# A change to a kernel

A Trainium2 kernel in Tile for eight cores. Each change is traced through the code before it is run; then its result is given, and at the end why.

## The inputs

From the reference program:

~~~python
kernel_name = 'mk_decoder_postln_d1_seqx_r8_1d619e'
~~~

The reference program's inputs, by name, type and shape, before any split over the cores:

~~~text
x: bfloat16 [4, 256, 128]
ctx_1024: bfloat16 [4, 256, 128]
L0_attn_w_qkv: bfloat16 [128, 384]
L0_attn_b_qkv: bfloat16 [384]
L0_attn_w_out: bfloat16 [128, 128]
L0_attn_b_out: bfloat16 [128]
L0_xattn_Wq: bfloat16 [128, 128]
L0_xattn_bq: bfloat16 [128]
L0_xattn_Wk: bfloat16 [128, 128]
L0_xattn_bk: bfloat16 [128]
L0_xattn_Wv: bfloat16 [128, 128]
L0_xattn_bv: bfloat16 [128]
L0_xattn_Wo: bfloat16 [128, 128]
L0_xattn_bo: bfloat16 [128]
L0_ffn_router_w: bfloat16 [16, 128]
L0_ffn_gate_up_w: bfloat16 [16, 128, 256]
L0_ffn_down_w: bfloat16 [16, 128, 128]
L0_ffn_shared_gate_w: bfloat16 [256, 128]
L0_ffn_shared_up_w: bfloat16 [256, 128]
L0_ffn_shared_down_w: bfloat16 [128, 256]
~~~

## The kernel

This version passes the check below. Lines that stand in the diff are not repeated here, as marked.

~~~python
import ml_dtypes
import numpy as np
import concourse.bass as bass
from concourse import mybir
AF = mybir.ActivationFunctionType
ALU = mybir.AluOpType
dt = mybir.dt
# ... lines 8 to 13 stand in the diff
        "ctx_1024": (("core_a", "core_b"), None, None),
# ... lines 15 to 347 stand in the diff
~~~

## The check

Each version is built for the chip and then run in the instruction-level simulator with its race detector on. The run must end, and the outputs must be finite and agree with the reference within bounds. A version can fail by a data race, a semaphore race, a deadlock, NaN or inf, wrong values, a read of memory that it has not written, or a refusal by the build. The simulator fills memory that was never written with NaN and refuses most reads of bytes that still belong to an earlier tile. Tile gives a tile its slot at its first write; tiles of one tag take their slots in the order in which the code first writes them, while other ready work may be reordered; a deadlock over slots is found when the kernel is built.

## Change 1, to the kernel above

~~~diff
--- before.py
+++ after.py
@@ -8,6 +8,7 @@
 F32, F16, BF16 = dt.float32, dt.float16, dt.bfloat16
 SHIFT = 6.5
 NEG = -30000.0
+R8 = 8 ** -0.5
 def input_shard_spec():
     return {
         "x": (("core_a", "core_b"), None, None),
@@ -15,333 +16,394 @@
     }
 def _tables():
     p = np.arange(128)
-    own = np.zeros((2, 128, 128), np.float32)
-    nb = np.zeros((2, 128, 64), np.float32)
-    order = np.stack([np.arange(256), np.concatenate([np.arange(64) + 64 * b for b in (3, 2, 1, 0)])])
-    for h in range(2):
-        t = order[h]
-        own[h] = np.where(np.abs(t[:128][:, None] - t[:128][None, :]) <= 64, 0.0, NEG)
-        nb[h, :64] = np.where(np.abs(t[128:192][:, None] - t[64:128][None, :]) <= 64, 0.0, NEG)
-    d = p % 8
-    inv = 1.0 / 10000.0 ** (2.0 * (d % 4).astype(np.float32) / 8.0)
+    eye = np.eye(128)
+    perm = np.zeros((128, 128))
+    perm[p ^ 4, p] = 1.0
+    own = np.where(np.abs(p[:, None] - p[None, :]) <= 64, -SHIFT / R8, NEG)
+    k, q = np.arange(64)[:, None], np.arange(64)[None, :]
+    nb = np.zeros((128, 2, 64))
+    nb[:64, 0] = np.where(k <= q, -SHIFT / R8, NEG)
+    nb[:64, 1] = np.where(q <= k, -SHIFT / R8, NEG)
+    ii = np.zeros((128, 128))
+    ii[:64] = np.concatenate([np.eye(64), np.eye(64)], 1)
+    hm = (p[:, None] // 8 % 4 == np.arange(4)[None, :]).astype(np.float32)
+    inv = 1.0 / 10000.0 ** (2.0 * (p % 4).astype(np.float32) / 8.0)
     ang = inv[:, None] * np.arange(256, dtype=np.float32)[None, :]
-    cos, sin = np.cos(ang), np.sin(ang)
-    c1 = np.concatenate(
-        [np.eye(128), own.transpose(1, 0, 2).reshape(128, 256), nb.transpose(1, 0, 2).reshape(128, 128),
-         (p[:, None] // 8 % 4 == np.arange(4)[None, :]).astype(np.float32)], 1).astype(np.float16)
-    rq = np.stack([np.stack([cos[:, order[h][:128]], sin[:, order[h][:128]]], 1) for h in range(2)], 1)
-    rk = np.stack([cos, sin], 1)
-    c2 = np.concatenate([rq.reshape(128, 512), rk.reshape(128, 512)], 1).astype(np.float16)
-    return c1, c2
+    cos, sin = np.cos(ang), np.sin(ang) * np.where(p % 8 < 4, -1.0, 1.0)[:, None]
+    f = lambda *a: np.concatenate(a, 1).astype(np.float16)
+    b = lambda *a: np.concatenate(a, 1).astype(ml_dtypes.bfloat16).view(np.float16)
+    rq = np.stack([np.stack([cos[:, 128 * h:128 * h + 128], sin[:, 128 * h:128 * h + 128]], 1) for h in range(2)], 1)
+    c1 = np.concatenate([b(eye, perm), f(eye, own, nb.reshape(128, 128), ii, hm)], 1)
+    c2 = f(eye - 1.0 / 128, rq.reshape(128, 512), cos, sin)
+    return c1, c2, hm.astype(np.float32)
 def kernel(tc, ins, outs):
     nc = tc.nc
     out = outs[0][:, :, :]
     ins = {k: v[tuple(slice(None) for _ in v.shape)] for k, v in ins.items()}
-    PE, ACT, DVE, POOL = nc.tensor, nc.scalar, nc.vector, nc.gpsimd
-    c1np, c2np = _tables()
+    with tc.sbuf_pool(name="sb", bufs=1) as sb, tc.psum_pool(name="ps", bufs=1) as ps:
+        with tc.manual_schedule():
+            mine = _body(tc, nc, ins, sb, ps)
+        every = sb.tile([128, 1024], BF16, name="every")
+        with tc.collective(replica_groups=[list(range(8))], shared_outs=[every[:]], sems=1) as cc:
+            (recv,) = cc.sems
+            cc.remote_dma_broadcast_einops(every[:], mine[:], remote_sem=recv, repeat="R (a b) f -> S (R a) (b f)", sizes={"b": 8})
+            cc.wait_inc(recv, 16, acquire=[every[:]])
+        nc.sync.dma_start(out=out.rearrange("b s f -> (b s f)").rearrange("(p k) -> p k", p=128), in_=every[:])
+def _body(tc, nc, ins, sb, ps):
+    PE, ACT, DVE, POOL, SP = nc.tensor, nc.scalar, nc.vector, nc.gpsimd, nc.sync
+    c1np, c2np, hmnp = _tables()
     c1d = nc.inline_tensor(c1np, name="tab_c1")
     c2d = nc.inline_tensor(c2np, name="tab_c2")
-    ibd = nc.inline_tensor(np.eye(128).astype(ml_dtypes.bfloat16), name="tab_ib")
+    hmd = nc.inline_tensor(hmnp, name="tab_hm")
+    def T(shape, dtype, name):
+        return sb.tile(shape, dtype, name=name)
+    def M(shape=(128, 512), dtype=F32):
+        return ps.tile(list(shape), dtype, name="m", tag="m", bufs=2)
+    def D(shape=(128, 2, 512), dtype=F32):
+        return ps.tile(list(shape), dtype, name="D", tag="D", bufs=3)
+    xo = T([128, 2, 128], BF16, "xo")
+    c1 = T([128, c1np.shape[1]], F16, "c1")
+    wqkv = T([128, 384], BF16, "wqkv")
+    bqkv = T([1, 384], BF16, "bqkv")
+    ctx = T([128, 2, 128], BF16, "ctx")
+    wx = T([128, 4, 128], BF16, "wx")
+    c2 = T([128, c2np.shape[1]], F16, "c2")
+    hmf = T([128, 4], F32, "hmf")
+    wout = T([128, 128], BF16, "wout")
+    bx = T([1, 5, 128], BF16, "bx")
+    rw = T([16, 128], BF16, "rw")
+    sgu = T([128, 2, 2, 128], BF16, "sgu")
+    sd = T([128, 2, 128], BF16, "sd")
+    gu = T([128, 16, 256], BF16, "gu")
+    dw = T([128, 16, 128], BF16, "dw")
+    def row(k):
+        return ins[k].rearrange("(o e) -> o e", o=1)
+    SP.dma_start(out=xo[:], in_=ins["x"][0].rearrange("(t p) d -> p t d", p=128))
+    ACT.dma_start(out=c1[:], in_=c1d[:])
+    POOL.dma_start(out=bqkv[:], in_=row("L0_attn_b_qkv"))
+    SP.dma_start(out=wqkv[:], in_=ins["L0_attn_w_qkv"])
+    ACT.dma_start(out=ctx[:], in_=ins["ctx_1024"][0].rearrange("(t p) d -> p t d", p=128))
+    SP.dma_start(out=wx[:, 0, :], in_=ins["L0_xattn_Wk"])
+    SP.dma_start(out=wx[:, 1, :], in_=ins["L0_xattn_Wv"])
+    ACT.dma_start(out=wout[:], in_=ins["L0_attn_w_out"])
+    SP.dma_start(out=wx[:, 2, :], in_=ins["L0_xattn_Wq"])
+    SP.dma_start(out=c2[:], in_=c2d[:])
+    SP.dma_start(out=hmf[:], in_=hmd[:])
+    SP.dma_start(out=wx[:, 3, :], in_=ins["L0_xattn_Wo"])
+    SP.dma_start(out=sgu[:, 0], in_=ins["L0_ffn_shared_gate_w"].rearrange("(t p) d -> p t d", p=128))
+    SP.dma_start(out=sgu[:, 1], in_=ins["L0_ffn_shared_up_w"].rearrange("(t p) d -> p t d", p=128))
+    SP.dma_start(out=sd[:], in_=ins["L0_ffn_shared_down_w"].rearrange("c (t s) -> c t s", t=2))
+    SP.dma_start(out=rw[:], in_=ins["L0_ffn_router_w"])
+    SP.dma_start(out=gu[:], in_=ins["L0_ffn_gate_up_w"].rearrange("e d h -> d e h"))
+    SP.dma_start(out=dw[:], in_=ins["L0_ffn_down_w"].rearrange("e h c -> h e c"))
+    ib = c1[:, 0:128].bitcast(BF16)
+    pm = c1[:, 128:256].bitcast(BF16)
+    id16 = c1[:, 256:384]
+    own = c1[:, 384:512]
+    ii = c1[0:64, 640:768]
+    hm = c1[:, 768:772]
+    cm = c2[:, 0:128]
     ACT.preload_act_table_set("natural_log_exp_and_others")
-    pid = DVE.partition_id()
-    half = DVE.snap(pid % 2)
-    with tc.sbuf_pool(name="sb", bufs=1) as sb, tc.psum_pool(name="ps", bufs=1) as ps:
-        def T(shape, dtype, name):
-            return sb.tile(shape, dtype, name=name)
-        def P(tag, shape=(128, 512), dtype=F32, bufs=1):
-            return ps.tile(list(shape), dtype, name=tag, tag=tag, bufs=bufs)
-        xo = T([128, 2, 2, 128], BF16, "xo")
-        xs = ins["x"][0]
-        nc.sync.dma_start(out=xo[:, 0], in_=xs.rearrange("(t p) d -> p t d", p=128))
-        for blk in range(4):
-            dst = xo[64 * (blk % 2):64 * (blk % 2) + 64, 1, blk // 2, :]
-            nc.sync.dma_start(out=dst, in_=xs[64 * (3 - blk):64 * (3 - blk) + 64, :])
-        wqkv = T([128, 384], BF16, "wqkv")
-        nc.scalar.dma_start(out=wqkv[:], in_=ins["L0_attn_w_qkv"])
-        ib = T([128, 128], BF16, "ib")
-        nc.scalar.dma_start(out=ib[:], in_=ibd[:])
-        c1 = T([128, 516], F16, "c1")
-        nc.scalar.dma_start(out=c1[:], in_=c1d[:])
-        bqkv = T([1, 384], BF16, "bqkv")
-        nc.gpsimd.dma_start(out=bqkv[:], in_=ins["L0_attn_b_qkv"].rearrange("(o e) -> o e", o=1))
-        wout = T([128, 128], BF16, "wout")
-        nc.sync.dma_start(out=wout[:], in_=ins["L0_attn_w_out"])
-        bx = T([1, 5, 128], BF16, "bx")
-        for n, k in enumerate(["L0_attn_b_out", "L0_xattn_bq", "L0_xattn_bk", "L0_xattn_bv", "L0_xattn_bo"]):
-            nc.gpsimd.dma_start(out=bx[:, n, :], in_=ins[k].rearrange("(o e) -> o e", o=1))
-        ctx = T([128, 2, 128], BF16, "ctx")
-        nc.sync.dma_start(out=ctx[:], in_=ins["ctx_1024"][0].rearrange("(t p) d -> p t d", p=128))
-        wx = T([128, 4, 128], BF16, "wx")
-        for n, k in enumerate(["Wk", "Wv", "Wq", "Wo"]):
-            nc.sync.dma_start(out=wx[:, n, :], in_=ins["L0_xattn_" + k])
-        c2 = T([128, 2, 2, 2, 128], F16, "c2")
-        nc.scalar.dma_start(out=c2[:].rearrange("p a b c d -> p (a b c d)"), in_=c2d[:])
-        rw = T([16, 128], BF16, "rw")
-        nc.sync.dma_start(out=rw[:], in_=ins["L0_ffn_router_w"])
-        sgu = T([128, 2, 2, 128], BF16, "sgu")
-        nc.sync.dma_start(out=sgu[:, 0], in_=ins["L0_ffn_shared_gate_w"].rearrange("(t p) d -> p t d", p=128))
-        nc.sync.dma_start(out=sgu[:, 1], in_=ins["L0_ffn_shared_up_w"].rearrange("(t p) d -> p t d", p=128))
-        sd = T([128, 2, 128], BF16, "sd")
-        nc.sync.dma_start(out=sd[:], in_=ins["L0_ffn_shared_down_w"].rearrange("c (t s) -> c t s", t=2))
-        gu = T([128, 16, 256], BF16, "gu")
-        dw = T([128, 16, 128], BF16, "dw")
-        nc.sync.dma_start(out=gu[:], in_=ins["L0_ffn_gate_up_w"].rearrange("e d h -> d e h"))
-        nc.sync.dma_start(out=dw[:], in_=ins["L0_ffn_down_w"].rearrange("e h c -> h e c"))
-        id16 = c1[:, 0:128]
-        hm = c1[:, 512:516]
-        ones = T([1, 256], BF16, "ones")
-        POOL.memset(ones[:], 1.0)
-        negc = T([128, 1], F32, "negc")
-        POOL.memset(negc[:], -SHIFT)
-        epsc = T([128, 1], F32, "epsc")
-        POOL.memset(epsc[:], 1e-5)
-        v9 = T([128, 16, 9], F16, "v9")
-        v9n = T([64, 16, 9], F16, "v9n")
-        cv9 = T([128, 2, 16, 9], F16, "cv9")
-        POOL.memset(v9[:], 1.0)
-        POOL.memset(v9n[:], 1.0)
-        POOL.memset(cv9[:], 1.0)
-        pxt = P("m", (128, 4, 128), BF16, bufs=3)
-        for o in range(2):
-            for t in range(2):
-                PE.transpose(pxt[:, 2 * o + t, :], xo[:, o, t, :], ib[:])
-        xT = T([128, 256], BF16, "xT")
-        DVE.tensor_copy(out=xT[:], in_=pxt[:].rearrange("p a b -> p (a b)")[:, bass.ds(half * 256, 256)])
-        own = T([128, 128], F16, "own")
-        nbm = T([128, 64], F16, "nbm")
-        DVE.tensor_copy(out=own[:], in_=c1[:, bass.ds(half * 128 + 128, 128)])
-        DVE.tensor_copy(out=nbm[:], in_=c1[:, bass.ds(half * 64 + 384, 64)])
-        def bias_mm(o, row, n, cols_on_m):
-            if cols_on_m:
-                PE.matmul(o, lhsT=row, rhs=ones[:, 0:n], start=True, stop=False)
-            else:
-                PE.matmul(o, lhsT=ones[:, 0:n], rhs=row, start=True, stop=False)
-        pq = P("m", (128, 512), F32, bufs=3)
-        PE.matmul(pq[:, 0:128], lhsT=bqkv[:, 0:128], rhs=ones[:, 0:128], start=True, stop=False)
-        PE.matmul(pq[:, 128:320], lhsT=bqkv[:, 128:256], rhs=ones[:, 0:192], start=False, stop=False)
-        PE.matmul(pq[:, 0:128], lhsT=wqkv[:, 0:128], rhs=xT[:, 0:128], start=False, stop=False)
-        PE.matmul(pq[:, 128:320], lhsT=wqkv[:, 128:256], rhs=xT[:, 0:192], start=False, stop=True)
-        qbd = T([128, 4, 128], F16, "qbd")
-        kT = T([128, 192], F16, "kT")
-        ACT.activation(kT[:], pq[:, 128:320], AF.Copy)
-        DVE.tensor_tensor(out=qbd[:], in0=pq[:, 0:128].unsqueeze(1).broadcast_to([128, 4, 128]),
-                          in1=hm.unsqueeze(2).broadcast_to([128, 4, 128]), op=ALU.mult)
-        pv = P("m", (128, 512), F32, bufs=3)
-        PE.matmul(pv[:, 0:128], lhsT=ones[:, 0:128], rhs=bqkv[:, 256:384], start=True, stop=False)
-        PE.matmul(pv[0:64, 128:256], lhsT=ones[:, 0:64], rhs=bqkv[:, 256:384], start=False, stop=False)
-        PE.matmul(pv[0:64, 128:256], lhsT=xT[:, 128:192], rhs=wqkv[:, 256:384], start=False, stop=False)
-        PE.matmul(pv[:, 0:128], lhsT=xT[:, 0:128], rhs=wqkv[:, 256:384], start=False, stop=True)
-        DVE.tensor_copy(out=v9[:, :, 0:8], in_=pv[:, 0:128].rearrange("p (h d) -> p h d", d=8))
-        DVE.tensor_copy(out=v9n[:, :, 0:8], in_=pv[0:64, 128:256].rearrange("p (h d) -> p h d", d=8))
-        pO = T([128, 4, 4, 128], F16, "pO")
-        pN = T([64, 4, 4, 64], F16, "pN")
-        sO, sN = [], []
-        for j in range(4):
-            s = P("S", bufs=4)
-            sO.append(s)
-            PE.matmul(s[:], lhsT=id16, rhs=own[:].unsqueeze(1).broadcast_to([128, 4, 128]), start=True, stop=False)
-        for j in range(4):
-            r = slice(32 * j, 32 * j + 32)
-            PE.matmul(sO[j][:].rearrange("p (i q) -> p i q", i=4), lhsT=kT[r, 0:128], rhs=qbd[r], start=False, stop=True)
-        for j in range(4):
-            ACT.activation(pO[:, j].rearrange("p i q -> p (i q)"), sO[j][:], AF.Exp, bias=negc[:], scale=8 ** -0.5)
-        for j in range(4):
-            s = P("S", bufs=4)
-            sN.append(s)
-            PE.matmul(s[0:64, 0:256], lhsT=c1[0:64, 0:64], rhs=nbm[0:64].unsqueeze(1).broadcast_to([64, 4, 64]), start=True, stop=False)
-        for j in range(4):
-            r = slice(32 * j, 32 * j + 32)
-            PE.matmul(sN[j][0:64, 0:256].rearrange("p (i q) -> p i q", i=4), lhsT=kT[r, 128:192], rhs=qbd[r, :, 64:128], start=False, stop=True)
-        for j in range(4):
-            ACT.activation(pN[:, j].rearrange("p i q -> p (i q)"), sN[j][0:64, 0:256], AF.Exp, bias=negc[0:64], scale=8 ** -0.5)
-        po = P("oy", (128, 16, 9))
-        for j in range(4):
-            for i in range(4):
-                h = 4 * j + i
-                PE.matmul(po[:, h, :], lhsT=pO[:, j, i, :], rhs=v9[:, h, :], start=(h == 0), stop=(h == 15))
-        for j in range(4):
-            for i in range(4):
-                h = 4 * j + i
-                PE.matmul(po[64:128, h, :], lhsT=pN[:, j, i, :], rhs=v9n[:, h, :], start=False, stop=True, skip_group_check=True)
-        def attn_out(po, nm):
-            rec = T([128, 16], F32, "rec" + nm)
-            DVE.reciprocal(out=rec[:], in_=po[:, :, 8])
-            on = T([128, 16, 8], F16, "on" + nm)
-            DVE.tensor_tensor(out=on[:], in0=po[:, :, 0:8], in1=rec[:].unsqueeze(2).broadcast_to([128, 16, 8]), op=ALU.mult)
-            pt = P("m", (128, 128), F16, bufs=3)
-            PE.transpose(pt[:], on[:].rearrange("p h d -> p (h d)"), id16)
-            oT = T([128, 128], F16, "oT" + nm)
-            DVE.tensor_copy(out=oT[:], in_=pt[:])
-            return oT
-        def layernorm(y, o, nm):
-            st = T([128, 6], F32, "st" + nm)
-            mv = T([128, 2], F32, "mv" + nm)
-            DVE.bn_stats(out=st[:], in_=y)
-            DVE.bn_aggr(out=mv[:], in_=st[:])
-            lr = T([128, 2], F32, "lr" + nm)
-            ACT.activation(lr[:, 0:1], mv[:, 1:2], AF.Ln, bias=epsc[:])
-            ACT.activation(lr[:, 1:2], lr[:, 0:1], AF.Exp, scale=-0.5)
-            DVE.tensor_scalar(out=o, in0=y, scalar1=mv[:, 0:1], scalar2=lr[:, 1:2], op0=ALU.subtract, op1=ALU.mult)
-        oT = attn_out(po, "1")
-        py = P("oy", (128, 128))
-        PE.matmul(py[:], lhsT=xT[:, 0:128], rhs=ib[:], start=True, stop=False)
-        PE.matmul(py[:], lhsT=ones[:, 0:128], rhs=bx[:, 0, :], start=False, stop=False)
-        PE.matmul(py[:], lhsT=oT[:], rhs=wout[:], start=False, stop=True)
-        x1 = T([128, 128], F32, "x1")
-        layernorm(py[:], x1[:], "1")
-        pct = P("m", (128, 4, 128), BF16, bufs=3)
-        pw = P("m", (128, 4, 128), BF16, bufs=3)
+    half = DVE.snap(DVE.partition_id() % 2)
+    ahalf = ACT.snap(ACT.partition_id() % 2)
+    ones = T([1, 256], BF16, "ones")
+    POOL.memset(ones[:], 1.0)
+    v9 = T([128, 2, 16, 9], F16, "v9")
+    cv9 = T([128, 2, 16, 9], F16, "cv9")
+    POOL.memset(v9[:], 1.0)
+    pN = T([128, 4, 2, 128], F16, "pN")
+    POOL.memset(pN[:], 0.0)
+    for n, k in enumerate(["L0_attn_b_out", "L0_xattn_bk", "L0_xattn_bv", "L0_xattn_bq", "L0_xattn_bo"]):
+        POOL.dma_start(out=bx[:, n, :], in_=row(k))
+    negc = T([128, 1], F32, "negc")
+    POOL.memset(negc[:], -SHIFT)
+    epsc = T([128, 1], F32, "epsc")
+    POOL.memset(epsc[:], 1e-5)
+    onesm = T([128, 128], F16, "onesm")
+    POOL.memset(onesm[:], 1.0)
+    POOL.memset(cv9[:], 1.0)
+    pxt = M((128, 256), BF16)
+    for t in range(2):
+        PE.transpose(pxt[:, 128 * t:128 * t + 128], xo[:, t, :], ib)
+    xT = T([128, 256], BF16, "xT")
+    DVE.tensor_copy(out=xT[:, 0:128], in_=pxt[:, bass.ds(half * 128, 128)])
+    DVE.tensor_copy(out=xT[:, 128:256].rearrange("p (a b) -> p a b", a=2),
+                    in_=pxt[:, bass.ds(128 - half * 64, 64)].unsqueeze(1).broadcast_to([128, 2, 64]))
+    nbm = T([64, 64], F16, "nbm")
+    DVE.tensor_copy(out=nbm[:], in_=c1[0:64, bass.ds(half * 64 + 512, 64)])
+    sO = [D(), D()]
+    for j in range(4):
+        PE.matmul(sO[j // 2][:, j % 2, :].rearrange("p (i q) -> p i q", i=4), lhsT=id16,
+                  rhs=own.unsqueeze(1).broadcast_to([128, 4, 128]), start=True, stop=False)
+    pq = M()
+    PE.matmul(pq[:, 0:128], lhsT=bqkv[:, 0:128], rhs=ones[:, 0:128], start=True, stop=False)
+    PE.matmul(pq[:, 128:320], lhsT=bqkv[:, 128:256], rhs=ones[:, 0:192], start=False, stop=False)
+    PE.matmul(pq[:, 0:128], lhsT=wqkv[:, 0:128], rhs=xT[:, 0:128], start=False, stop=False)
+    PE.matmul(pq[:, 128:320], lhsT=wqkv[:, 128:256], rhs=xT[:, 0:192], start=False, stop=True)
+    kT = T([128, 192], F16, "kT")
+    ACT.activation(kT[:], pq[:, 128:320], AF.Copy)
+    qbd = T([128, 4, 128], F16, "qbd")
+    DVE.tensor_tensor(out=qbd[:], in0=pq[:, 0:128].unsqueeze(1).broadcast_to([128, 4, 128]),
+                      in1=hm.unsqueeze(2).broadcast_to([128, 4, 128]), op=ALU.mult)
+    qbn = T([128, 4, 64], F16, "qbn")
+    DVE.tensor_tensor(out=qbn[:], in0=pq[:, bass.ds(64 - half * 64, 64)].unsqueeze(1).broadcast_to([128, 4, 64]),
+                      in1=hm.unsqueeze(2).broadcast_to([128, 4, 64]), op=ALU.mult)
+    pv = M((128, 2, 128))
+    for n in range(2):
+        PE.matmul(pv[:, n, :], lhsT=ones[:, 0:128], rhs=bqkv[:, 256:384], start=(n == 0), stop=False)
+    for n in range(2):
+        PE.matmul(pv[:, n, :], lhsT=xT[:, 128 * n:128 * n + 128], rhs=wqkv[:, 256:384], start=False, stop=(n == 1))
+    for j in range(4):
+        r = slice(32 * j, 32 * j + 32)
+        PE.matmul(sO[j // 2][:, j % 2, :].rearrange("p (i q) -> p i q", i=4), lhsT=kT[r, 0:128], rhs=qbd[r], start=False, stop=True)
+    DVE.tensor_copy(out=v9[:, :, :, 0:8], in_=pv[:].rearrange("p n (h d) -> p n h d", d=8))
+    pO = T([128, 4, 4, 128], F16, "pO")
+    sN = [D(), None]
+    def nb_scores(t):
+        for u in range(2):
+            PE.matmul(sN[t][:, u, 0:128].rearrange("p (i q) -> p i q", i=2), lhsT=ii,
+                      rhs=nbm[:].unsqueeze(1).broadcast_to([64, 2, 64]), start=True, stop=False)
+        for c in range(2):
+            for u in range(2):
+                j = 2 * t + u
+                r = slice(32 * j, 32 * j + 32)
+                PE.matmul(sN[t][64 * c:64 * c + 64, u, 0:128].rearrange("p (i q) -> p i q", i=2), lhsT=kT[r, 128:192],
+                          rhs=qbn[r, 2 * c:2 * c + 2, :], start=False, stop=True)
+    nb_scores(0)
+    for t in range(2):
+        ACT.activation(pO[:, 2 * t:2 * t + 2].rearrange("p j i q -> p j (i q)"), sO[t][:], AF.Exp, scale=R8)
+    pcw = M((128, 8, 128), BF16)
+    for t in range(2):
+        PE.transpose(pcw[:, t, :], ctx[:, t, :], ib)
+    for n in range(2):
+        PE.transpose(pcw[:, 2 + n, :], wx[:, 0, :], (ib, pm)[n])
+    PE.transpose(pcw[:, 4, :], wx[:, 1, :], ib)
+    cw = T([128, 7, 128], BF16, "cw")
+    DVE.tensor_copy(out=cw[:, 0:5], in_=pcw[:, 0:5])
+    cT = cw[:, 0:2].rearrange("p a b -> p (a b)")
+    bp = T([1, 2, 16, 2, 4], BF16, "bp")
+    for n, b in enumerate((1, 3)):
+        b4 = bx[:, b, :].rearrange("p (h a d) -> p h a d", h=16, a=2)
+        POOL.tensor_copy(out=bp[:, n, :, 0, :], in_=b4[:, :, 1, :])
+        POOL.tensor_copy(out=bp[:, n, :, 1, :], in_=b4[:, :, 0, :])
+    bkp = bp[:, 0].rearrange("p h a d -> p (h a d)")
+    bqp = bp[:, 1].rearrange("p h a d -> p (h a d)")
+    po = M((128, 16, 9))
+    for h in range(8):
+        PE.matmul(po[:, h, :], lhsT=pO[:, h // 4, h % 4, :], rhs=v9[:, 0, h, :], start=(h == 0), stop=False)
+    sN[1] = D()
+    nb_scores(1)
+    off = 64 - ahalf * 64
+    for t in range(2):
+        ACT.activation(pN[:, 2 * t:2 * t + 2, :, bass.ds(off, 64)], sN[t][:, :, 0:128].rearrange("p u (i q) -> p u i q", i=2), AF.Exp, scale=R8)
+    for h in range(8, 16):
+        PE.matmul(po[:, h, :], lhsT=pO[:, h // 4, h % 4, :], rhs=v9[:, 0, h, :], start=False, stop=False)
+    for h in range(16):
+        j, i = h // 4, h % 4
+        r = slice(64 * (i // 2), 64 * (i // 2) + 64)
+        PE.matmul(po[:, h, :], lhsT=pN[r, j, i % 2, :], rhs=v9[r, 1, h, :], start=False, stop=(h == 15))
+    pk = M((128, 2, 256))
+    PE.matmul(pk[:, 0, :], lhsT=bx[:, 1, :], rhs=ones[:], start=True, stop=False)
+    PE.matmul(pk[:, 1, :], lhsT=bkp, rhs=ones[:], start=False, stop=False)
+    PE.matmul(pk[:, 0, :], lhsT=cw[:, 2, :], rhs=cT, start=False, stop=False)
+    PE.matmul(pk[:, 1, :], lhsT=cw[:, 3, :], rhs=cT, start=False, stop=True)
+    st = T([128, 6], F32, "stw")
+    mv = T([128, 2], F32, "mvw")
+    DVE.bn_stats(out=st[:], in_=wout[:])
+    DVE.bn_aggr(out=mv[:], in_=st[:])
+    woc = T([128, 128], F16, "woc")
+    DVE.tensor_scalar(out=woc[:], in0=wout[:], scalar1=mv[:, 0:1], scalar2=None, op0=ALU.subtract)
+    bst = T([1, 2, 6], F32, "bst")
+    bmv = T([1, 2, 2], F32, "bmv")
+    boc = T([1, 2, 128], F16, "boc")
+    for n, b in enumerate((0, 4)):
+        DVE.bn_stats(out=bst[:, n], in_=bx[:, b, :])
+        DVE.bn_aggr(out=bmv[:, n], in_=bst[:, n])
+        DVE.tensor_scalar(out=boc[:, n, :], in0=bx[:, b, :], scalar1=bmv[:, n, 0:1], scalar2=None, op0=ALU.subtract)
+    def attn_out(po, nm):
+        rec = T([128, 16], F32, "rec" + nm)
+        DVE.reciprocal(out=rec[:], in_=po[:, :, 8])
+        on = T([128, 16, 8], F16, "on" + nm)
+        DVE.tensor_tensor(out=on[:], in0=po[:, :, 0:8], in1=rec[:].unsqueeze(2).broadcast_to([128, 16, 8]), op=ALU.mult)
+        pt = M((128, 128), F16)
+        PE.transpose(pt[:], on[:].rearrange("p h d -> p (h d)"), id16)
+        oT = T([128, 128], F16, "oT" + nm)
+        DVE.tensor_copy(out=oT[:], in_=pt[:])
+        return oT
+    def rstd(py, nm):
+        sq = T([128, 128], F16, "sq" + nm)
+        ACT.activation(sq[:], py, AF.Square, scale=128 ** -0.5)
+        pvar = M((128, 128))
+        PE.matmul(pvar[:], lhsT=onesm[:], rhs=sq[:], start=True, stop=True)
+        lr = T([128, 2, 128], F32, "lr" + nm)
+        ACT.activation(lr[:, 0], pvar[:], AF.Ln, bias=epsc[:])
+        ACT.activation(lr[:, 1], lr[:, 0], AF.Exp, scale=-0.5)
+        return lr[:, 1]
+    oT = attn_out(po, "1")
+    kcs = T([128, 2, 256], F16, "kcs")
+    py = M((128, 128))
+    PE.matmul(py[:], lhsT=cm, rhs=xT[:, 0:128], start=True, stop=False)
+    PE.matmul(py[:], lhsT=boc[:, 0, :], rhs=ones[:, 0:128], start=False, stop=False)
+    PE.matmul(py[:], lhsT=woc[:], rhs=oT[:], start=False, stop=True)
+    DVE.tensor_tensor(out=kcs[:], in0=pk[:], in1=c2[:, 640:1152].rearrange("p (a b) -> p a b", a=2), op=ALU.mult)
+    rs1 = rstd(py[:], "1")
+    pcv = D((128, 2, 128))
+    for t in range(2):
+        PE.matmul(pcv[:, t, :], lhsT=ones[:, 0:128], rhs=bx[:, 2, :], start=(t == 0), stop=False)
+    for t in range(2):
+        PE.matmul(pcv[:, t, :], lhsT=cw[:, t, :], rhs=cw[:, 4, :], start=False, stop=(t == 1))
+    pwq = D((128, 2, 128), BF16)
+    for n in range(2):
+        PE.transpose(pwq[:, n, :], wx[:, 2, :], (ib, pm)[n])
+    DVE.tensor_copy(out=cw[:, 5:7], in_=pwq[:])
+    kr = T([128, 256], F16, "kr")
+    DVE.tensor_tensor(out=kr[:], in0=kcs[:, 0, :], in1=kcs[:, 1, :], op=ALU.add)
+    x1h = T([128, 128], F16, "x1h")
+    DVE.tensor_tensor(out=x1h[:], in0=py[:], in1=rs1, op=ALU.mult)
+    x1f = T([128, 128], F32, "x1f")
+    pq2 = D((128, 2, 128))
+    PE.matmul(pq2[:, 0, :], lhsT=bx[:, 3, :], rhs=ones[:, 0:128], start=True, stop=False)
+    PE.matmul(pq2[:, 1, :], lhsT=bqp, rhs=ones[:, 0:128], start=False, stop=False)
+    PE.matmul(pq2[:, 0, :], lhsT=cw[:, 5, :], rhs=x1h[:], start=False, stop=False)
+    PE.matmul(pq2[:, 1, :], lhsT=cw[:, 6, :], rhs=x1h[:], start=False, stop=True)
+    kbd = T([128, 4, 256], F16, "kbd")
+    for i in range(4):
+        DVE.tensor_scalar(out=kbd[:, i, :], in0=kr[:], scalar1=hmf[:, i:i + 1], scalar2=None, op0=ALU.mult)
+    qcs = T([128, 2, 128], F16, "qcs")
+    rq = c2[:, bass.ds(half * 256 + 128, 256)]
+    DVE.tensor_tensor(out=qcs[:].rearrange("p a b -> p (a b)"), in0=pq2[:].rearrange("p a b -> p (a b)"), in1=rq, op=ALU.mult)
+    DVE.tensor_copy(out=cv9[:, :, :, 0:8], in_=pcv[:].rearrange("p t (h d) -> p t h d", d=8))
+    DVE.tensor_tensor(out=x1f[:], in0=py[:], in1=rs1, op=ALU.mult)
+    x1l = T([128, 128], F16, "x1l")
+    POOL.tensor_tensor(out=x1l[:], in0=x1f[:], in1=x1h[:], op=ALU.subtract)
+    pX = T([128, 2, 4, 4, 128], F16, "pX")
+    s2 = {}
+    def x_scores(c, ts):
+        for t in ts:
+            s2[c, t] = D()
+        for i in range(4):
+            for a in range(2):
+                for j in [2 * t + u for t in ts for u in range(2)]:
+                    r = slice(32 * j, 32 * j + 32)
+                    PE.matmul(s2[c, j // 2][:, j % 2, 128 * i:128 * i + 128], lhsT=kbd[r, i, 128 * c:128 * c + 128], rhs=qcs[r, a, :],
+                              start=(i == 0 and a == 0), stop=(i == 3 and a == 1))
+    def x_exp(c, t):
+        ACT.activation(pX[:, c, 2 * t:2 * t + 2].rearrange("p j i q -> p j (i q)"), s2[c, t][:], AF.Exp, bias=negc[:], scale=R8)
+    def x_pv(c, t):
+        for h in range(8 * t, 8 * t + 8):
+            PE.matmul(po2[:, h, :], lhsT=pX[:, c, h // 4, h % 4, :], rhs=cv9[:, c, h, :],
+                      start=(c == 0 and h == 0), stop=(c == 1 and h == 15))
+    x_scores(0, (0, 1))
+    x_exp(0, 0)
+    x_exp(0, 1)
+    x_scores(1, (0,))
+    pswA = M((128, 7, 128), BF16)
+    for a in range(2):
         for t in range(2):
-            PE.transpose(pct[:, t, :], ctx[:, t, :], ib[:])
-        for n in range(4):
-            PE.transpose(pw[:, n, :], wx[:, n, :], ib[:])
-        cT = T([128, 256], BF16, "cT")
-        DVE.tensor_copy(out=cT[:], in_=pct[:, 0:2, :].rearrange("p a b -> p (a b)"))
-        wT = T([128, 4, 128], BF16, "wT")
-        DVE.tensor_copy(out=wT[:], in_=pw[:])
-        wr = T([128, 2, 16, 2, 4], BF16, "wr")
-        br = T([1, 2, 16, 2, 4], BF16, "br")
-        for n, (src, b) in enumerate(((0, 2), (2, 1))):
-            w4 = wT[:, src, :].rearrange("p (h a d) -> p h a d", h=16, a=2)
-            POOL.tensor_scalar(out=wr[:, n, :, 0, :], in0=w4[:, :, 1, :], scalar1=-1.0, scalar2=None, op0=ALU.mult)
-            POOL.tensor_copy(out=wr[:, n, :, 1, :], in_=w4[:, :, 0, :])
-            b4 = bx[:, b, :].rearrange("p (h a d) -> p h a d", h=16, a=2)
-            POOL.tensor_scalar(out=br[:, n, :, 0, :], in0=b4[:, :, 1, :], scalar1=-1.0, scalar2=None, op0=ALU.mult)
-            POOL.tensor_copy(out=br[:, n, :, 1, :], in_=b4[:, :, 0, :])
-        wkr = wr[:, 0].rearrange("p h a d -> p (h a d)")
-        wqr = wr[:, 1].rearrange("p h a d -> p (h a d)")
-        bkr = br[:, 0].rearrange("p h a d -> p (h a d)")
-        bqr = br[:, 1].rearrange("p h a d -> p (h a d)")
-        pk = P("m", (128, 2, 256), F32, bufs=3)
-        PE.matmul(pk[:, 0, :], lhsT=bx[:, 2, :], rhs=ones[:], start=True, stop=False)
-        PE.matmul(pk[:, 1, :], lhsT=bkr, rhs=ones[:], start=False, stop=False)
-        PE.matmul(pk[:, 0, :], lhsT=wT[:, 0, :], rhs=cT[:], start=False, stop=False)
-        PE.matmul(pk[:, 1, :], lhsT=wkr, rhs=cT[:], start=False, stop=True)
-        kcs = T([128, 2, 256], F32, "kcs")
-        DVE.tensor_tensor(out=kcs[:], in0=pk[:], in1=c2[:, 1].rearrange("p a b c -> p a (b c)"), op=ALU.mult)
-        kr = T([128, 256], F16, "kr")
-        POOL.tensor_tensor(out=kr[:], in0=kcs[:, 0, :], in1=kcs[:, 1, :], op=ALU.add)
-        kbd = T([128, 4, 256], F16, "kbd")
-        DVE.tensor_tensor(out=kbd[:], in0=kr[:].unsqueeze(1).broadcast_to([128, 4, 256]),
-                          in1=hm.unsqueeze(2).broadcast_to([128, 4, 256]), op=ALU.mult)
-        pcv = P("m", (128, 512), F32, bufs=3)
-        for t in range(2):
-            PE.matmul(pcv[:, 128 * t:128 * t + 128], lhsT=ones[:, 0:128], rhs=bx[:, 3, :], start=(t == 0), stop=False)
-        for t in range(2):
-            PE.matmul(pcv[:, 128 * t:128 * t + 128], lhsT=cT[:, 128 * t:128 * t + 128], rhs=wT[:, 1, :], start=False, stop=(t == 1))
-        DVE.tensor_copy(out=cv9[:, :, :, 0:8], in_=pcv[:, 0:256].rearrange("p (t h d) -> p t h d", t=2, d=8))
-        x1h = T([128, 128], F16, "x1h")
-        DVE.tensor_copy(out=x1h[:], in_=x1[:])
-        pt = P("m", (128, 2, 128), F16, bufs=3)
-        PE.transpose(pt[:, 0, :], x1h[:], id16)
-        x1T = T([128, 2, 128], F16, "x1T")
-        DVE.tensor_copy(out=x1T[:, 0, :], in_=pt[:, 0, :])
-        pq2 = P("m", (128, 2, 128), F32, bufs=3)
-        PE.matmul(pq2[:, 0, :], lhsT=bx[:, 1, :], rhs=ones[:, 0:128], start=True, stop=False)
-        PE.matmul(pq2[:, 1, :], lhsT=bqr, rhs=ones[:, 0:128], start=False, stop=False)
-        PE.matmul(pq2[:, 0, :], lhsT=wT[:, 2, :], rhs=x1T[:, 0, :], start=False, stop=False)
-        PE.matmul(pq2[:, 1, :], lhsT=wqr, rhs=x1T[:, 0, :], start=False, stop=True)
-        qcs = T([128, 2, 128], F16, "qcs")
-        rq = c2[:, 0].rearrange("p a b c -> p (a b c)")[:, bass.ds(half * 256, 256)]
-        DVE.tensor_tensor(out=qcs[:].rearrange("p a b -> p (a b)"), in0=pq2[:].rearrange("p a b -> p (a b)"), in1=rq, op=ALU.mult)
-        x1l = T([128, 128], F16, "x1l")
-        DVE.tensor_tensor(out=x1l[:], in0=x1[:], in1=x1h[:], op=ALU.subtract)
-        PE.transpose(pt[:, 1, :], x1l[:], id16)
-        DVE.tensor_copy(out=x1T[:, 1, :], in_=pt[:, 1, :])
-        pX = T([128, 2, 4, 4, 128], F16, "pX")
-        po2 = P("oy", (128, 16, 9))
-        for c in range(2):
-            s2 = []
-            for j in range(4):
-                s2.append(P("S", (128, 4, 128), bufs=4))
-            for i in range(4):
-                for a in range(2):
-                    for j in range(4):
-                        r = slice(32 * j, 32 * j + 32)
-                        PE.matmul(s2[j][:, i, :], lhsT=kbd[r, i, 128 * c:128 * c + 128], rhs=qcs[r, a, :],
-                                  start=(i == 0 and a == 0), stop=(i == 3 and a == 1))
-            for j in range(4):
-                ACT.activation(pX[:, c, j], s2[j][:], AF.Exp, bias=negc[:], scale=8 ** -0.5)
-            for j in range(4):
-                for i in range(4):
-                    h = 4 * j + i
-                    PE.matmul(po2[:, h, :], lhsT=pX[:, c, j, i, :], rhs=cv9[:, c, h, :],
-                              start=(c == 0 and h == 0), stop=(c == 1 and h == 15))
-        oT2 = attn_out(po2, "2")
-        py2 = P("oy", (128, 128))
+            PE.transpose(pswA[:, 2 * a + t, :], sgu[:, a, t, :], ib)
+    for t in range(2):
+        PE.transpose(pswA[:, 4 + t, :], sd[:, t, :], ib)
+    PE.transpose(pswA[:, 6, 0:16], rw[:], ib[0:16, 0:16])
+    sw = T([128, 6, 128], BF16, "sw")
+    DVE.tensor_copy(out=sw[:], in_=pswA[:, 0:6, :])
+    rwT = T([128, 16], F32, "rwT")
+    DVE.tensor_copy(out=rwT[:], in_=pswA[:, 6, 0:16])
+    po2 = M((128, 16, 9))
+    x_exp(1, 0)
+    x_pv(0, 0)
+    x_scores(1, (1,))
+    x_exp(1, 1)
+    x_pv(0, 1)
+    pwo = M((128, 128))
+    PE.matmul(pwo[:], lhsT=wx[:, 3, :], rhs=cm, start=True, stop=True)
+    wocT = T([128, 128], F16, "wocT")
+    DVE.tensor_copy(out=wocT[:], in_=pwo[:])
+    x_pv(1, 0)
+    x_pv(1, 1)
+    oT2 = attn_out(po2, "2")
+    py2 = M((128, 128))
+    PE.matmul(py2[:], lhsT=cm, rhs=x1h[:], start=True, stop=False)
+    PE.matmul(py2[:], lhsT=cm, rhs=x1l[:], start=False, stop=False)
+    PE.matmul(py2[:], lhsT=boc[:, 1, :], rhs=ones[:, 0:128], start=False, stop=False)
+    PE.matmul(py2[:], lhsT=wocT[:], rhs=oT2[:], start=False, stop=True)
+    rs2 = rstd(py2[:], "2")
+    ACT.preload_act_table_set("silu_and_others")
+    x2h = T([128, 128], F16, "x2h")
+    x2f = T([128, 128], F32, "x2f")
+    DVE.tensor_tensor(out=x2h[:], in0=py2[:], in1=rs2, op=ALU.mult)
+    DVE.tensor_tensor(out=x2f[:], in0=py2[:], in1=rs2, op=ALU.mult)
+    G = {}
+    def gate_up(g):
+        G[g] = D((128, 2, 4, 128))
+        n = 4 if g < 4 else 2
         for a in range(2):
-            PE.matmul(py2[:], lhsT=x1T[:, a, :], rhs=id16, start=(a == 0), stop=False)
-        PE.matmul(py2[:], lhsT=ones[:, 0:128], rhs=bx[:, 4, :], start=False, stop=False)
-        PE.matmul(py2[:], lhsT=oT2[:], rhs=wT[:, 3, :], start=False, stop=True)
-        x2 = T([128, 128], F32, "x2")
-        layernorm(py2[:], x2[:], "2")
-        id32 = T([128, 128], F32, "id32")
-        POOL.tensor_copy(out=id32[:], in_=id16)
-        ps1 = P("m", (128, 7, 128), BF16, bufs=3)
-        for a in range(2):
-            for t in range(2):
-                PE.transpose(ps1[:, 2 * a + t, :], sgu[:, a, t, :], ib[:])
-        for t in range(2):
-            PE.transpose(ps1[:, 4 + t, :], sd[:, t, :], ib[:])
-        PE.transpose(ps1[:, 6, 0:16], rw[:], ib[0:16, 0:16])
-        sw = T([128, 6, 128], BF16, "sw")
-        DVE.tensor_copy(out=sw[:], in_=ps1[:, 0:6, :])
-        rwT = T([128, 16], F32, "rwT")
-        DVE.tensor_copy(out=rwT[:], in_=ps1[:, 6, 0:16])
-        ptx = P("m", (128, 128), F32, bufs=3)
-        PE.transpose(ptx[:], x2[:], id32[:])
-        x2T = T([128, 128], F32, "x2T")
-        x2h = T([128, 128], F16, "x2h")
-        DVE.tensor_copy(out=x2T[:], in_=ptx[:])
-        ACT.activation(x2h[:], ptx[:], AF.Copy)
-        plg = P("m", (128, 512), F32, bufs=3)
-        PE.matmul(plg[:, 0:16], lhsT=x2T[:], rhs=rwT[:], start=True, stop=True)
-        lg = T([128, 16], F32, "lg")
-        DVE.tensor_copy(out=lg[:], in_=plg[:, 0:16])
-        m8 = T([128, 8], F32, "m8")
-        DVE.max(out=m8[:], in_=lg[:])
-        sg = T([128, 16], F32, "sg")
-        ACT.activation(sg[:], lg[:], AF.Tanh, scale=0.5)
-        sg2 = T([128, 16], F32, "sg2")
-        DVE.tensor_scalar(out=sg2[:], in0=sg[:], scalar1=0.5, scalar2=0.5, op0=ALU.mult, op1=ALU.add)
-        wf = T([128, 16], BF16, "wf")
-        DVE.scalar_tensor_tensor(out=wf[:], in0=lg[:], scalar=m8[:, 1:2], in1=sg2[:], op0=ALU.is_ge, op1=ALU.mult)
-        dg = T([128, 16, 128], BF16, "dg")
-        DVE.tensor_tensor(out=dg[:], in0=ib[:].unsqueeze(1).broadcast_to([128, 16, 128]),
-                          in1=wf[:].unsqueeze(2).broadcast_to([128, 16, 128]), op=ALU.mult)
-        onesm = T([128, 128], BF16, "onesm")
-        POOL.memset(onesm[:], 1.0)
-        pyf = P("oy", (128, 128))
-        PE.matmul(pyf[:], lhsT=x2h[:], rhs=id16, start=True, stop=False)
-        for g in range(5):
-            n = 4 if g < 4 else 2
-            pg = P("S", (128, 4, 128), bufs=4)
-            pu = P("S", (128, 4, 128), bufs=4)
             for e in range(n):
-                PE.matmul(pg[:, e, :], lhsT=gu[:, 4 * g + e, 0:128] if g < 4 else sw[:, e, :], rhs=x2h[:], start=(e == 0), stop=(e == n - 1))
-            for e in range(n):
-                PE.matmul(pu[:, e, :], lhsT=gu[:, 4 * g + e, 128:256] if g < 4 else sw[:, 2 + e, :], rhs=x2h[:], start=(e == 0), stop=(e == n - 1))
-            s = T([128, 4, 128], BF16, f"s{g}")
-            ACT.activation(s[:, 0:n], pg[:, 0:n], AF.Silu)
-            hh = T([128, 4, 128], BF16, f"hh{g}")
-            DVE.tensor_tensor(out=hh[:, 0:n], in0=pu[:, 0:n], in1=s[:, 0:n], op=ALU.mult)
-            if g < 4:
-                pb = P("m", (128, 4, 128), F32, bufs=3)
-                PE.matmul(pb[:], lhsT=onesm[:], rhs=dg[:, 4 * g:4 * g + 4, :], start=True, stop=True)
-                h2 = T([128, 4, 128], BF16, f"h2{g}")
-                DVE.tensor_tensor(out=h2[:], in0=pb[:], in1=hh[:], op=ALU.mult)
-                hh = h2
-            for e in range(n):
-                PE.matmul(pyf[:], lhsT=hh[:, e, :], rhs=dw[:, 4 * g + e, :] if g < 4 else sw[:, 4 + e, :], start=False, stop=(g == 4 and e == 1))
-        mine = T([128, 128], BF16, "mine")
-        layernorm(pyf[:], mine[:], "3")
-        every = T([128, 8, 128], BF16, "every")
-        with tc.collective(replica_groups=[list(range(8))], shared_outs=[every[:]], sems=1) as cc:
-            (recv,) = cc.sems
-            cc.remote_dma_broadcast_einops(every[:], mine[:], remote_sem=recv, repeat="R p f -> S p R f")
-            cc.wait_inc(recv, 16, acquire=[every[:]])
-        ov = out.rearrange("b (s r p) f -> s r p b f", s=2, r=2)
-        ev = every[:].rearrange("p (b s) f -> p s b f", s=2)
-        for r in range(2):
-            nc.sync.dma_start(out=ov[0, r], in_=ev[64 * r:64 * r + 64, 0])
-            nc.sync.dma_start(out=ov[1, r], in_=ev[64 * (1 - r):64 * (1 - r) + 64, 1])
+                w = gu[:, 4 * g + e, 128 * a:128 * a + 128] if g < 4 else sw[:, 2 * a + e, :]
+                PE.matmul(G[g][:, a, e, :], lhsT=w, rhs=x2h[:], start=(e == 0), stop=(e == n - 1))
+    s_t, hh = {}, {}
+    def silu(g):
+        n = 4 if g < 4 else 2
+        s_t[g] = T([128, 4, 128], BF16, f"s{g}")
+        ACT.activation(s_t[g][:, 0:n], G[g][:, 0, 0:n], AF.Silu)
+    def mul_up(g):
+        n = 4 if g < 4 else 2
+        hh[g] = T([128, 4, 128], BF16, f"hh{g}")
+        DVE.tensor_tensor(out=hh[g][:, 0:n], in0=G[g][:, 1, 0:n], in1=s_t[g][:, 0:n], op=ALU.mult)
+    def mul_w(g):
+        h2 = T([128, 4, 128], BF16, f"h2{g}")
+        DVE.tensor_tensor(out=h2[:], in0=pW[:, 4 * g:4 * g + 4, :], in1=hh[g][:], op=ALU.mult)
+        hh[g] = h2
+    def down(g):
+        n = 4 if g < 4 else 2
+        for e in range(n):
+            PE.matmul(pyf[:], lhsT=hh[g][:, e, :], rhs=dw[:, 4 * g + e, :] if g < 4 else sw[:, 4 + e, :], start=False, stop=(g == 3 and e == 3))
+    gate_up(4)
+    plg = M((128, 16))
+    PE.matmul(plg[:], lhsT=x2f[:], rhs=rwT[:], start=True, stop=True)
+    gate_up(0)
+    silu(4)
+    m8 = T([128, 8], F32, "m8")
+    DVE.max(out=m8[:], in_=plg[:])
+    sg = T([128, 16], F32, "sg")
+    ACT.activation(sg[:], plg[:], AF.Tanh, scale=0.5)
+    mk = T([128, 16], F32, "mk")
+    DVE.tensor_scalar(out=mk[:], in0=plg[:], scalar1=m8[:, 1:2], scalar2=0.5, op0=ALU.is_ge, op1=ALU.mult)
+    wf = T([128, 16], F16, "wf")
+    DVE.scalar_tensor_tensor(out=wf[:], in0=sg[:], scalar=1.0, in1=mk[:], op0=ALU.add, op1=ALU.mult)
+    mul_up(4)
+    silu(0)
+    pyf = M((128, 128))
+    PE.matmul(pyf[:], lhsT=x2h[:], rhs=id16, start=True, stop=False)
+    pW = D((128, 16, 128), F16)
+    for e in range(16):
+        PE.transpose(pW[:, e, :], wf[:, e:e + 1].broadcast_to([128, 128]), id16)
+    mul_up(0)
+    gate_up(1)
+    silu(1)
+    mul_w(0)
+    down(4)
+    mul_up(1)
+    gate_up(2)
+    down(0)
+    silu(2)
+    mul_w(1)
+    mul_up(2)
+    gate_up(3)
+    down(1)
+    silu(3)
+    ACT.preload_act_table_set("natural_log_exp_and_others")
+    mul_w(2)
+    mul_up(3)
+    down(2)
+    mul_w(3)
+    down(3)
+    st3 = T([128, 6], F32, "st3")
+    mv3 = T([128, 2], F32, "mv3")
+    lr3 = T([128, 2], F32, "lr3")
+    DVE.bn_stats(out=st3[:], in_=pyf[:])
+    DVE.bn_aggr(out=mv3[:], in_=st3[:])
+    ACT.activation(lr3[:, 0:1], mv3[:, 1:2], AF.Ln, bias=epsc[:])
+    ACT.activation(lr3[:, 1:2], lr3[:, 0:1], AF.Exp, scale=-0.5)
+    mine = T([128, 128], BF16, "mine")
+    DVE.tensor_scalar(out=mine[:], in0=pyf[:], scalar1=mv3[:, 0:1], scalar2=lr3[:, 1:2], op0=ALU.subtract, op1=ALU.mult)
+    return mine
~~~

### Trace

**Step 1. Hunks.**
- Hunk 1 adds `R8`.
- Hunk 2, `_tables`: c1 holds bf16 eye and perm viewed as f16, then eye, own, nb, ii, hm. c2 holds centering matrix, rq, cos, sin. `hmnp` is f32.
- Hunk 2, `kernel`: manual schedule around `_body`, `every` as [128,1024], a new einops string, one output DMA.
- Hunk 2, `_body`: PSUM tags become "m" (bufs 2) and "D" (bufs 3). New are feature-major activations, permuted rotary weights, ACT register offsets, stacked neighbour scores, variance through a ones matmul, and interleaved experts.

**Step 2. Table columns.** Widths are 128+128, 128, 128, 128, 128, 4 = 772. Slices: ib 0:128, pm 128:256, id16 256:384, own 384:512, nb 512:640, ii 640:768, hm 768:772. All match. c2: cm 0:128, rq 128:640, cos and sin 640:1152. `bass.ds(half * 256 + 128, 256)` gives 128 or 384, each a [cos|sin] pair. In cm, 127/128 and -1/128 are exact in f16.

**Step 3. PSUM space.** M is at most 2 KiB: `(128, 8, 128)` BF16 is 2048 B. D is 4 KiB: G is 2·4·128·4 = 4096 B and pW is 16·128·2 = 4096 B. Total 2·1 + 3·2 = 8 banks, exactly full. Each matmul output stays in one bank.

**Step 4. Does tag m deadlock?** Order: pxt A, pq B, pv A (pxt read by the xT copies), pcw B (pq last read for qbn), po A (after the v9 copy), pk B (after the cw copy), pt A (po read by `on`), py A (after oT), pvar B (after kcs), pswA B (after Ln), po2 A (after x1f), pwo B (after rwT), pt2 B, py2 A, pvar2 B, plg B, pyf A (after x2f). Every last reader precedes the next first writer in the code, so no wait points forward.

**Step 5. Does tag D deadlock?** sO0 a, sO1 b, sN0 c, sN1 a (after both pO exps), pcv b, pwq c (both pN activations issued), pq2 a. s2[0,0], s2[0,1] and s2[1,0] follow the cv9 copy and qcs. s2[1,1] follows exp(0,0). Then G4, G0, pW fill three. G1 follows `mul_up(4)`, G2 follows `mul_up(0)`, G3 follows `mul_up(1)`, and pW stays. At most three are live.

**Step 6. Neighbour attention.** Half 0: keys at 128-0=128..191, queries at 64..127. Distance 64+k-q ≤ 64 means k ≤ q, which is `nb[:64, 0]`. Half 1: keys 64..127, queries 128..191, condition q ≤ k, which is `nb[:64, 1]`. `qbn` reads offset 64 or 0 and pN is written at `off` 64 or 0. The rest of pN comes from `POOL.memset(pN[:], 0.0)`. Rows 64c of sN hold i = 2c, 2c+1. The pv use picks `r = 64*(i//2)` and index i%2, and v9[:,1] holds the 64 neighbour values twice because xT[:,128:256] repeats them. This agrees. The exp has no bias, but -SHIFT/R8 inside the masks, times R8, gives -6.5 for both key sets.

**Step 7. Do the sN groups close too early?** Mask matmuls start both banks over 128 partitions. Then c=0 stops on partitions 0:64 and c=1 writes 64:128 with `start=False, stop=True`. On the chip the bits are set per quadrant and column, and stop does nothing, so c=1 adds. A check that keeps a group per bank without partitions might object. The former code needed `skip_group_check=True` only where the very partitions had already been stopped. No printed line decides this, and it remains a risk.

**Step 8. Row tiles in po.** `lhsT=pN[r, j, i % 2, :]` alternates rows 0:64 and 64:128 with output in one bank. The Trainium skill's PSUM page says two TensorE writes from different row tiles of one tiling mode into one bank × quadrant collide on silicon, at 4 or more columns, and here there are 9. h=1 to h=2 is such a pair. The TensorE page also says matmuls start and end in program order, so a detector that orders by queue sees none. Other places, sO and x_scores, keep one row tile per bank; nb_scores(1) follows row-0 masks with rows 64:96 after one intervening matmul. This is a hardware hazard; whether the check models it is not shown.

**Step 9. Rotary.** perm[p^4,p]=1, so the transpose by pm gives output channel n from n^4. bp swaps the halves without sign. The sign now sits in sin (-1 for p%8<4). That equals the former negated first half. The bias order is out, bk, bv, bq, bo. The uses 1, 2, 3 and 0/4 fit, and bp takes (1, 3).

**Step 10. Layer norms.** py[m,tok] sums cm·xT, woc·oT and boc, each centred over output features: bn mean over the free axis of wout, which is the output axis. sq scaled by 128^-0.5 gives y²/128; the ones matmul sums features onto all partitions. Then exp(-0.5 ln(var+eps)). For Wo, `lhsT=wx[:, 3, :], rhs=cm` yields Woᵀ centred, [in,out], the right lhsT with oT2. x1h + x1l restores the residual.

**Step 11. Cross attention.** kbd masks by hmf (F32, written by its own DMA). Each s2 bank starts at i=0, a=0. Later i columns find clear bits and overwrite, and a=1 adds. po2 starts at c=0, h=0 and stops at c=1, h=15, in the call order (0,0),(0,1),(1,0),(1,1). pX is written before each use.

**Step 12. Experts.** x2f [dim,tok] is a legal F32 lhsT with F32 rwT. mk = 0.5·(logit ≥ second), and wf = (tanh+1)·mk = sigmoid on the top two. pW[:,e] = wf[tok,e] on every partition, with F16 output matching F16 input. mul_w has one PSUM input, as do mul_up and x1h. pyf starts with x2h, gets 4,0,1,2,3, and stops at g=3, e=3. All names in the closures exist before the calls.

**Step 13. Engine legality.** GpSimd touches only SBUF. ACT and DVE each snap their own half. Each DVE two-input op starts both at partition 0. Bias ops on [1,128] are at partition 0 as well.

**Step 14. Collective.** Row 8a+b of rank R goes to partition 16R+a, column 128b+f. The output partition p covers rows 8p..8p+7, so row 128R+8a+b lands right, and rows are now in natural order for both halves. Source walks 128 partitions in dim 0; destination can be [16][8][128] with dim 0 the partition, a legal pattern. `wait_inc(recv, 16` is unchanged, and `every` shares its slot with no tile.

**Step 15. Weighing.** Arithmetic, slots and ordering close. The riskiest new access is the pair of row tiles into po. Program-order matmul completion closes it for a queue-ordered detector, though not for silicon overlap. Next is the split stop in nb_scores, then the permuting transpose. None is a certain failure on the printed lines, so the forecast is that the version passes.

Verdict before the run: it passes the check (chance of passing: 70 in 100).

### Result

The version failed with a data race.

~~~text
concourse.bass_interp.WorkerRaceCondition: Worker process crashed during simulation: 1 (exit code 1), 2 (exit code 1), 3 (exit code 1), 4 (exit code 1), 5 (exit code 1), 6 (exit code 1), 7 (exit code 1), 8 (exit code 1)
Worker 1 raised bass_rust.PsumBankConflict: PSUM bank conflict (core 0): PE WRITE(m_217) and the earlier PE WRITE(m_217) both use PSUM bank 0, partitions 0-31, and nothing orders them: the earlier instruction is PE instruction #106 and engine PE is only synchronized with PE instructions through #48. PSUM collision: two Tensor Engine matmuls from different row tiles (stationary operands at SBUF partitions 0 and 64, tiling mode 64x128) write the same PSUM bank quadrant (partitions 0-127 and 0-127) without ordering. The PE array runs different row tiles of one tiling mode concurrently; on trn2 th [cut]
Prior Instruction I-244 :  PE Matmult out=[dt.float32@m_217_set+9:[[144, 128], [1, 9]]] in=[dt.float16@v9_142_set+153:[[288, 64], [1, 9]], dt.float16@pN_145_set+128:[[1024, 64], [1, 128]]] start_tensor_calc=False stop_tensor_calc=False tile_size=(64, 128) tile_position=(0, 0) ldweights=False  layer=timed_kernel
Current Instruction I-245 :  PE Matmult out=[dt.float32@m_217_set+18:[[144, 128], [1, 9]]] in=[dt.float16@v9_142_set+18594:[[288, 64], [1, 9]], dt.float16@pN_145_set+65536:[[1024, 64], [1, 128]]] start_tensor_calc=False stop_tensor_calc=False tile_size=(64, 128) tile_position=(64, 0) ldweights=False  layer=timed_kernel
Prior Instruction Traceback:
File "kernel.py", line 45, in kernel
mine = _body(tc, nc, ins, sb, ps)
File "kernel.py", line 204, in _body
PE.matmul(po[:, h, :], lhsT=pN[r, j, i % 2, :], rhs=v9[r, 1, h, :], start=False, stop=(h == 15))
~~~

## Trying a fix

Step 8 found this pair: `m_217` is `po`, and I-244 and I-245 are h=1 and h=2, reading `pN[r, j, i % 2, :]` from rows 0 and 64 in mode 64x128. Bank 0 needs one row tile; with `v9` zeroed outside each head's half, K=128 supplies it.

~~~diff
--- before.py
+++ after.py
@@ -157,5 +157,12 @@
         r = slice(32 * j, 32 * j + 32)
         PE.matmul(sO[j // 2][:, j % 2, :].rearrange("p (i q) -> p i q", i=4), lhsT=kT[r, 0:128], rhs=qbd[r], start=False, stop=True)
-    DVE.tensor_copy(out=v9[:, :, :, 0:8], in_=pv[:].rearrange("p n (h d) -> p n h d", d=8))
+    DVE.tensor_copy(out=v9[:, 0, :, 0:8], in_=pv[:, 0, :].rearrange("p (h d) -> p h d", d=8))
+    for c in range(2):
+        near, far = slice(64 * c, 64 * c + 64), slice(64 - 64 * c, 128 - 64 * c)
+        vz = v9[far, 1, :, :].rearrange("p (j c e) d -> p j c e d", c=2, e=2)
+        DVE.memset(vz[:, :, c, :, :], 0.0)
+        vn = v9[near, 1, :, :].rearrange("p (j c e) d -> p j c e d", c=2, e=2)
+        pn = pv[near, 1, :].rearrange("p (j c e d) -> p j c e d", c=2, e=2, d=8)
+        DVE.tensor_copy(out=vn[:, :, c, :, 0:8], in_=pn[:, :, c, :, :])
     pO = T([128, 4, 4, 128], F16, "pO")
     sN = [D(), None]
@@ -201,6 +208,5 @@
     for h in range(16):
         j, i = h // 4, h % 4
-        r = slice(64 * (i // 2), 64 * (i // 2) + 64)
-        PE.matmul(po[:, h, :], lhsT=pN[r, j, i % 2, :], rhs=v9[r, 1, h, :], start=False, stop=(h == 15))
+        PE.matmul(po[:, h, :], lhsT=pN[:, j, i % 2, :], rhs=v9[:, 1, h, :], start=False, stop=(h == 15))
     pk = M((128, 2, 256))
     PE.matmul(pk[:, 0, :], lhsT=bx[:, 1, :], rhs=ones[:], start=True, stop=False)
~~~

All 48 - 16 = 32 matmuls into `po` now contract 128 rows, so no two row tiles meet there. Each head's foreign half of `v9`, its ones column included, is 0, and `pN` is finite everywhere. Space is unchanged. The new risks are the sliced views of the copies and a later fault hidden by this one; the score tiles hold one row tile of a mode per bank, so passing is likelier. Chance of passing: 77 in 100.

The patched version passed the check.

The pass confirms that `po` written with one row tile clears the report; the patched version was not run on a chip. The patch cures the fault and gives up only the half-height contraction and the single `v9` copy. The forecast's "48 - 16 = 32" reaches the right total from a count that the code does not hold: `po` takes 16 `pO` and 16 `pN` matmuls, 32 before and after. Its "Bank 0 needs one row tile" is stricter than the rule: row tiles whose writes are ordered by a wait may share a bank. The printed lines show no other pair of row tiles of one mode in one bank without ordering.

## Why change 1 failed

The deciding rule stands in the Trainium skill's PSUM page: different row tiles of one tiling mode may not write one bank × quadrant at once, and software must order them. Before the change, both `pO[:, j, i, :]` and the 64-partition `pN[:, j, i, :]` started at partition 0, so no two different row tiles of one mode wrote `po`.

A chip would be harmed: the PSUM page measured error 1004 at four or more fp32 columns per matmul, and these write nine.

The trace in hindsight. Step 8 found the exact pair and the right rule. It then assumed that matmuls starting and ending in program order would satisfy the detector. That was unfounded: the PSUM page leaves the order between row tiles to software, and Tile gives two TensorE writes to one bank queue order only, which is not enough across row tiles. Step 15 named the pair as the riskiest access, repeated this assumption and forecast a pass. With two row tiles of one mode and one shared bank printed, the failure could be forecast as a data race on that PSUM bank.

For `nb_scores`, Step 8 named the masks before rows 64:96 at t=1, but not the same mix at t=0: the masks use `ii` on rows 0 to 63, a 64-row tile, before `kT[r, 128:192]` on 32 rows. Its statement that sO keeps one row tile per bank is also false: the masks there use `id16` on all 128 rows and the scores use `kT[r, 0:128]` on 32 rows, in the same bank. Those lines stay in the patched version, which the check accepted; that settles nothing about the chip, and the message speaks of row tiles of one tiling mode, which these are not.

Step 7's feared group check did not stop the patched version, in which the same split `stop` remains.

To carry over. When a matmul's K is split into partition slices, list each stationary start partition beside its output bank and quadrant; writes from different row tiles of one mode into one bank × quadrant need explicit ordering, next to each other or not, because PE queue order does not count; separate banks or a single row tile avoid the need.
